# Mixture-of-experts half rewritten from dense per-expert compute to routed dispatch: slot assignment, row scatter, per-tile expert weights, gather and combine

A Trainium2 kernel in Tile, reviewed for correctness before it was run.

## The reference

~~~python
import numpy as np
import jax
import jax.numpy as jnp
def _softmax(x, axis=-1):
    return jax.nn.softmax(x, axis=axis)
def _gelu(x):
    return jax.nn.gelu(x, approximate=True)
def _silu(x):
    return jax.nn.silu(x)
def _sigmoid(x):
    return jax.nn.sigmoid(x)
def _layernorm(x, axis=-1, eps=1e-05):
    m = jnp.mean(x, axis=axis, keepdims=True)
    v = jnp.var(x, axis=axis, keepdims=True)
    return (x - m) / jnp.sqrt(v + eps)
def _scatter_add(tgt, idx, src, axis=0):
    return tgt.at[idx].add(src)
def _segment_sum(src, seg, n):
    return jax.ops.segment_sum(src, seg, n)
kernel_name = 'mk_prb_d1_jaxref_r4_178328'
def setup_inputs(seed: int=0):
    np.random.seed(seed)
    _w = jnp.asarray
    def _L0_attn_setup():
        import jax, jax.numpy as jnp
        import numpy as np
        B, T, C = (64, 64, 256)
        N_HEAD, HEAD_SIZE, KV_RANK = (16, 64, 128)
        BLOCK_SIZE = 64
        key = jax.random.key(seed)
        ks = jax.random.split(key, 5)
        HD = N_HEAD * HEAD_SIZE
        def init(k, shape):
            fan_in = shape[0]
            bound = 1.0 / np.sqrt(fan_in)
            return jax.random.uniform(k, shape, jnp.float32, -bound, bound)
        return {'x': jax.random.normal(ks[0], (B, T, C), jnp.float32), 'w_kv_down': init(ks[1], (C, KV_RANK)), 'w_kv_up': init(ks[2], (KV_RANK, 2 * HD)), 'w_q': init(ks[3], (C, HD)), 'w_out': init(ks[4], (HD, C))}
    _L0_attn_in = _L0_attn_setup()
    def _L0_ffn_setup():
        import jax, jax.numpy as jnp
        import numpy as np
        H = 256
        I = 128
        E = 8
        K = 2
        SI = I * 2
        B, S = (2, 256)
        def _mlp(x, gw, uw, dw):
            return jax.nn.silu(x @ gw.T) * (x @ uw.T) @ dw.T
        key = jax.random.key(seed)
        ks = jax.random.split(key, 9)
        s = 0.02
        return {'x': jax.random.normal(ks[0], (B, S, H), jnp.float32), 'gate_w': jax.random.normal(ks[1], (E, H), jnp.float32) * s, 'lb_bias': jnp.zeros((E,), jnp.float32), 'expert_gate_w': jax.random.normal(ks[2], (E, I, H), jnp.float32) * s, 'expert_up_w': jax.random.normal(ks[3], (E, I, H), jnp.float32) * s, 'expert_down_w': jax.random.normal(ks[4], (E, H, I), jnp.float32) * s, 'shared_gate_w': jax.random.normal(ks[5], (SI, H), jnp.float32) * s, 'shared_up_w': jax.random.normal(ks[6], (SI, H), jnp.float32) * s, 'shared_down_w': jax.random.normal(ks[7], (H, SI), jnp.float32) * s}
    _L0_ffn_in = _L0_ffn_setup()
    _d = {'L0_attn_x': _L0_attn_in['x'], 'L0_attn_w_kv_down': _L0_attn_in['w_kv_down'], 'L0_attn_w_kv_up': _L0_attn_in['w_kv_up'], 'L0_attn_w_q': _L0_attn_in['w_q'], 'L0_attn_w_out': _L0_attn_in['w_out'], 'L0_ffn_gate_w': _L0_ffn_in['gate_w'], 'L0_ffn_lb_bias': _L0_ffn_in['lb_bias'], 'L0_ffn_expert_gate_w': _L0_ffn_in['expert_gate_w'], 'L0_ffn_expert_up_w': _L0_ffn_in['expert_up_w'], 'L0_ffn_expert_down_w': _L0_ffn_in['expert_down_w'], 'L0_ffn_shared_gate_w': _L0_ffn_in['shared_gate_w'], 'L0_ffn_shared_up_w': _L0_ffn_in['shared_up_w'], 'L0_ffn_shared_down_w': _L0_ffn_in['shared_down_w']}
    _x0 = _d['L0_attn_x']
    _d['L0_attn_x'] = jax.random.normal(jax.random.fold_in(jax.random.key(seed), 1), (8, 512, 256), dtype=_x0.dtype)
    del _x0
    return _d
def reference(L0_attn_x, L0_attn_w_kv_down, L0_attn_w_kv_up, L0_attn_w_q, L0_attn_w_out, L0_ffn_gate_w, L0_ffn_lb_bias, L0_ffn_expert_gate_w, L0_ffn_expert_up_w, L0_ffn_expert_down_w, L0_ffn_shared_gate_w, L0_ffn_shared_up_w, L0_ffn_shared_down_w):
    def _L0_attn_ref(x, w_kv_down, w_kv_up, w_q, w_out):
        import jax, jax.numpy as jnp
        import numpy as np
        B, T, C = (64, 64, 256)
        N_HEAD, HEAD_SIZE, KV_RANK = (16, 64, 128)
        BLOCK_SIZE = 64
        Bx, Tx, Cx = x.shape
        HD = N_HEAD * HEAD_SIZE
        latent_kv = x @ w_kv_down
        kv = latent_kv @ w_kv_up
        k, v = (kv[..., :HD], kv[..., HD:])
        k = k.reshape(Bx, Tx, N_HEAD, HEAD_SIZE)
        v = v.reshape(Bx, Tx, N_HEAD, HEAD_SIZE)
        q = (x @ w_q).reshape(Bx, Tx, N_HEAD, HEAD_SIZE)
        scale = HEAD_SIZE ** (-0.5)
        att = jnp.einsum('bqhd,bkhd->bhqk', q, k) * scale
        causal = jnp.tril(jnp.ones((Tx, Tx), dtype=bool))
        att = jnp.where(causal, att, -jnp.inf)
        att = jax.nn.softmax(att, axis=-1)
        y = jnp.einsum('bhqk,bkhd->bqhd', att, v)
        y = y.reshape(Bx, Tx, HD)
        return y @ w_out
    def _L0_ffn_ref(x, gate_w, lb_bias, expert_gate_w, expert_up_w, expert_down_w, shared_gate_w, shared_up_w, shared_down_w):
        import jax, jax.numpy as jnp
        import numpy as np
        H = 256
        I = 128
        E = 8
        K = 2
        SI = I * 2
        B, S = (2, 256)
        def _mlp(x, gw, uw, dw):
            return jax.nn.silu(x @ gw.T) * (x @ uw.T) @ dw.T
        b, s, h = x.shape
        xf = x.reshape(-1, h)
        logits = xf @ gate_w.T + lb_bias
        scores = jax.nn.sigmoid(logits.astype(jnp.float32))
        topw, topi = jax.lax.top_k(scores, K)
        topw = (topw / (topw.sum(-1, keepdims=True) + 1e-08)).astype(x.dtype)
        out = jnp.zeros_like(xf)
        for e in range(E):
            m = topi == e
            sel = m.any(axis=-1)
            cnt = m.sum()
            wmean = (topw * m).sum() / jnp.maximum(cnt, 1).astype(topw.dtype)
            y = _mlp(xf, expert_gate_w[e], expert_up_w[e], expert_down_w[e])
            out = out + jnp.where(sel[:, None], y * wmean, jnp.zeros((), x.dtype))
        out = out.reshape(b, s, h)
        out = out + _mlp(x, shared_gate_w, shared_up_w, shared_down_w)
        return out
    x = L0_attn_x
    xn = _layernorm(x, axis=-1)
    x = x + _L0_attn_ref(xn, L0_attn_w_kv_down, L0_attn_w_kv_up, L0_attn_w_q, L0_attn_w_out) + _L0_ffn_ref(xn, L0_ffn_gate_w, L0_ffn_lb_bias, L0_ffn_expert_gate_w, L0_ffn_expert_up_w, L0_ffn_expert_down_w, L0_ffn_shared_gate_w, L0_ffn_shared_up_w, L0_ffn_shared_down_w)
    return x
_drawn_inputs = setup_inputs
def setup_inputs(seed=0):
    import zlib
    import numpy as np
    out = dict(_drawn_inputs(seed))
    spreads = {'L0_ffn_lb_bias': (0.0, 0.8)}
    factors = {'L0_attn_w_q': 32.606,
     'L0_ffn_gate_w': 7.838,
     'L0_ffn_expert_gate_w': 6.781,
     'L0_ffn_expert_up_w': 6.696,
     'L0_ffn_expert_down_w': 6.707,
     'L0_ffn_shared_gate_w': 3.38,
     'L0_ffn_shared_up_w': 3.345,
     'L0_ffn_shared_down_w': 3.349,
     'L0_attn_w_kv_down': 4.183,
     'L0_attn_w_kv_up': 3.732,
     'L0_attn_w_out': 3.748}
    for name, (base, spread) in spreads.items():
        noise = np.random.default_rng([zlib.crc32(name.encode()), seed]).standard_normal(out[name].shape)
        drawn = base * np.exp(spread * noise) if base else spread * noise
        out[name] = jnp.asarray(drawn.astype(out[name].dtype))
    for name, factor in factors.items():
        out[name] = (out[name] * factor).astype(out[name].dtype)
    return out
~~~

## The kernel before

This version passed the check below.

~~~python
from contextlib import ExitStack
import concourse.bass as bass
import concourse.tile as tile
from concourse import mybir
from concourse.bass import ds, ts
from concourse.masks import make_identity
from concourse._compat import with_exitstack
F32 = mybir.dt.float32
AF = mybir.ActivationFunctionType
ALU = mybir.AluOpType
AX = mybir.AxisListType
PSUM = bass.MemoryType.PSUM
DRAM = bass.MemoryType.DRAM
P = 128
MASKED = 1.0e30
NO_MIN = 3.0e38
@with_exitstack
def kernel_body(
    ctx: ExitStack,
    tc: tile.TileContext,
    x: bass.AP,
    w_kv_down: bass.AP,
    w_kv_up: bass.AP,
    w_q: bass.AP,
    w_out: bass.AP,
    gate_w: bass.AP,
    lb_bias: bass.AP,
    eg_w: bass.AP,
    eu_w: bass.AP,
    ed_w: bass.AP,
    sg_w: bass.AP,
    su_w: bass.AP,
    sd_w: bass.AP,
    out: bass.AP,
):
    nc = tc.nc
    B, T, C = x.shape
    NCC = C // P
    R = w_kv_down.shape[1]
    HD = w_q.shape[1]
    D = 64
    H = HD // D
    NPAIR = H // 2
    E = gate_w.shape[2]
    I = eg_w.shape[3]
    NS = sd_w.shape[1]
    NT = B * T
    NTILE = NT // P
    NQ = T // P
    VH = 8
    assert R == P and I == P and C == 256 and T == 512
    QSCALE = -(float(D) ** -0.5)
    HN = NTILE // 2
    const = ctx.enter_context(tc.tile_pool(name="const", bufs=1))
    attw = ctx.enter_context(tc.tile_pool(name="attw", bufs=1))
    big = ctx.enter_context(tc.tile_pool(name="big", bufs=1))
    rt = ctx.enter_context(tc.tile_pool(name="rt", bufs=1))
    dram = ctx.enter_context(tc.tile_pool(name="dram", bufs=1, space=DRAM))
    vp = ctx.enter_context(tc.tile_pool(name="vp", bufs=2))
    qkp = ctx.enter_context(tc.tile_pool(name="qkp", bufs=2))
    small = ctx.enter_context(tc.tile_pool(name="small", bufs=4))
    ps_big = ctx.enter_context(tc.tile_pool(name="ps_big", bufs=2, space=PSUM))
    ps_pt = ctx.enter_context(tc.tile_pool(name="ps_pt", bufs=2, space=PSUM))
    ps_mm = ctx.enter_context(tc.tile_pool(name="ps_mm", bufs=2, space=PSUM))
    xf = x.rearrange("b t c -> (b t) c")
    outf = out.rearrange("b t c -> (b t) c")
    xs = big.tile([P, NTILE, C], F32, name="xs")
    xnT = big.tile([P, NCC, NT], F32, name="xnT")
    LB = NTILE // 8
    for k in range(8):
        nc.sync.dma_start(
            xs[:, ts(k, LB), :],
            xf[ts(k, LB * P), :].rearrange("(n p) c -> p n c", p=P),
        )
    gate_sb = const.tile([P, NCC, E], F32, name="gate_sb")
    nc.scalar.dma_start(gate_sb, gate_w)
    lb_sb = const.tile([P, E], F32, name="lb_sb")
    nc.scalar.dma_start(lb_sb, lb_bias.broadcast_to([P, E]))
    ident = const.tile([P, P], F32, name="ident")
    make_identity(nc, ident)
    ones = const.tile([P, P], F32, name="ones")
    nc.gpsimd.memset(ones, 1.0)
    mask = const.tile([P, T], F32, name="mask")
    nc.gpsimd.memset(mask, 0.0)
    nc.gpsimd.affine_select(
        out=mask[:, T - P :],
        in_=mask[:, T - P :],
        compare_op=ALU.is_ge,
        fill=MASKED,
        base=0,
        pattern=[[-1, P]],
        channel_multiplier=1,
    )
    rank = const.tile([P, E], F32, name="rank")
    for e in range(E):
        nc.gpsimd.memset(rank[:, e : e + 1], float(E - e))
    ffn = ExitStack()
    ffw = ffn.enter_context(tc.tile_pool(name="ffw", bufs=1))
    hp = ffn.enter_context(tc.tile_pool(name="hp", bufs=12))
    sgp = ffn.enter_context(tc.tile_pool(name="sgp", bufs=2))
    ln = ffn.enter_context(ExitStack())
    lnp = ln.enter_context(tc.tile_pool(name="lnp", bufs=3))
    sg_sb = ffw.tile([P, NCC, NS * P], F32, name="sg_sb")
    nc.scalar.dma_start(sg_sb, sg_w)
    su_sb = ffw.tile([P, NCC, NS * P], F32, name="su_sb")
    nc.scalar.dma_start(su_sb, su_w)
    eg_sb = ffw.tile([P, NCC, E, I], F32, name="eg_sb")
    nc.scalar.dma_start(eg_sb, eg_w)
    eu_sb = ffw.tile([P, NCC, E, I], F32, name="eu_sb")
    nc.scalar.dma_start(eu_sb, eu_w)
    ed_sb = ffw.tile([P, E, C], F32, name="ed_sb")
    nc.scalar.dma_start(ed_sb, ed_w)
    sd_sb = ffw.tile([P, NS, C], F32, name="sd_sb")
    nc.scalar.dma_start(sd_sb, sd_w)
    wkd_sb = attw.tile([P, NCC, R], F32, name="wkd_sb")
    nc.sync.dma_start(wkd_sb, w_kv_down.rearrange("(c p) r -> p c r", p=P))
    wkv_sb = attw.tile([P, 2 * HD], F32, name="wkv_sb")
    nc.sync.dma_start(wkv_sb, w_kv_up)
    wq_sb = attw.tile([P, NCC, HD], F32, name="wq_sb")
    nc.sync.dma_start(wq_sb, w_q.rearrange("(c p) m -> p c m", p=P))
    wo_sb = attw.tile([P, NPAIR, C], F32, name="wo_sb")
    nc.sync.dma_start(wo_sb, w_out.rearrange("(k p) c -> p k c", p=P))
    ps_lg = ps_pt.tile([P, NTILE, E], F32, tag="pt", name="ps_lg")
    for k in range(8):
        mv = lnp.tile([P, LB, 2], F32, name="mv")
        for j in range(LB):
            st = lnp.tile([P, 6], F32, name="st")
            nc.vector.bn_stats(st, xs[:, k * LB + j, :])
            nc.vector.bn_aggr(mv[:, j, :], st)
        ve = lnp.tile([P, LB], F32, name="ve")
        nc.vector.tensor_scalar_add(ve, mv[:, :, 1], 1e-5)
        sd = lnp.tile([P, LB], F32, name="sd")
        nc.scalar.activation(sd, ve, AF.Sqrt)
        r0 = lnp.tile([P, LB], F32, name="r0")
        nc.vector.reciprocal(r0, sd)
        r2 = lnp.tile([P, LB], F32, name="r2")
        nc.vector.tensor_mul(r2, r0, r0)
        nc.vector.tensor_mul(r2, r2, ve)
        nc.vector.tensor_scalar(r2, r2, -0.5, 1.5, ALU.mult, ALU.add)
        rstd = lnp.tile([P, LB], F32, name="rstd")
        nc.vector.tensor_mul(rstd, r0, r2)
        for j2 in range(LB // 2):
            n0 = k * LB + 2 * j2
            ps_t = ps_mm.tile([P, NCC, 2 * P], F32, tag="mm", name="ps_t")
            for u in range(2):
                j = 2 * j2 + u
                xn = lnp.tile([P, C], F32, name="xn")
                nc.vector.tensor_scalar(
                    xn, xs[:, n0 + u, :], mv[:, j, 0:1], rstd[:, j : j + 1],
                    ALU.subtract, ALU.mult,
                )
                for cc in range(NCC):
                    nc.tensor.transpose(ps_t[:, cc, ts(u, P)], xn[:, ts(cc, P)], ident)
            nc.scalar.copy(xnT[:, :, ds(n0 * P, 2 * P)], ps_t)
            for u in range(2):
                n = n0 + u
                for cc in range(NCC):
                    nc.tensor.matmul(
                        ps_lg[:, n, :], xnT[:, cc, ts(n, P)], gate_sb[:, cc, :],
                        start=(cc == 0), stop=(cc == NCC - 1),
                    )
    ln.close()
    cbp = ffn.enter_context(tc.tile_pool(name="cbp", bufs=3))
    def bc_e(a):
        return a.unsqueeze(1).broadcast_to([P, NTILE, E])
    def bc_n(a):
        return a.unsqueeze(2).broadcast_to([P, NTILE, E])
    sc = rt.tile([P, NTILE, E], F32, name="sc")
    nc.vector.tensor_tensor(sc, ps_lg, bc_e(lb_sb), ALU.add)
    nc.scalar.activation(sc, sc, AF.Sigmoid)
    tmp = rt.tile([P, NTILE, E], F32, name="tmp")
    top, sel = [], []
    for k in range(2):
        m = rt.tile([P, NTILE], F32, name=f"top{k}")
        nc.vector.tensor_reduce(m, sc, AX.X, ALU.max)
        nc.vector.tensor_tensor(tmp, sc, bc_n(m), ALU.is_equal)
        nc.vector.tensor_tensor(tmp, tmp, bc_e(rank), ALU.mult)
        key = rt.tile([P, NTILE], F32, name=f"key{k}")
        nc.vector.tensor_reduce(key, tmp, AX.X, ALU.max)
        s = rt.tile([P, NTILE, E], F32, name=f"sel{k}")
        nc.vector.tensor_tensor(s, tmp, bc_n(key), ALU.is_equal)
        if k == 0:
            nc.vector.scalar_tensor_tensor(sc, s, -4.0, sc, ALU.mult, ALU.add)
        top.append(m)
        sel.append(s)
    wsum = rt.tile([P, NTILE], F32, name="wsum")
    nc.vector.tensor_tensor(wsum, top[0], top[1], ALU.add)
    nc.vector.tensor_scalar_add(wsum, wsum, 1e-8)
    nc.vector.reciprocal(wsum, wsum)
    for k in range(2):
        nc.vector.tensor_tensor(top[k], top[k], wsum, ALU.mult)
    stat = rt.tile([P, 2 * E], F32, name="stat")
    nc.vector.tensor_tensor(sc, sel[0], bc_n(top[0]), ALU.mult)
    nc.vector.tensor_tensor(tmp, sel[1], bc_n(top[1]), ALU.mult)
    nc.vector.tensor_tensor(sc, sc, tmp, ALU.add)
    nc.vector.tensor_tensor(sel[0], sel[0], sel[1], ALU.add)
    nc.vector.tensor_reduce(stat[:, 0:E], sc.rearrange("p n e -> p e n"), AX.X, ALU.add)
    nc.vector.tensor_reduce(stat[:, E:], sel[0].rearrange("p n e -> p e n"), AX.X, ALU.add)
    ps_st = ps_mm.tile([P, 2 * E], F32, tag="mm", name="ps_st")
    nc.tensor.matmul(ps_st, ones, stat, start=True, stop=True)
    cnt = rt.tile([P, E], F32, name="cnt")
    nc.vector.tensor_scalar_max(cnt, ps_st[:, E:], 1.0)
    nc.vector.reciprocal(cnt, cnt)
    wmean = rt.tile([P, E], F32, name="wmean")
    nc.vector.tensor_tensor(wmean, ps_st[:, 0:E], cnt, ALU.mult)
    coef = rt.tile([P, 2, E, HN], F32, name="coef")
    for h in range(2):
        nc.vector.tensor_tensor(
            coef[:, h],
            sel[0][:, ts(h, HN), :].rearrange("p n e -> p e n"),
            wmean.unsqueeze(2).broadcast_to([P, E, HN]),
            ALU.mult,
        )
    ps_c = ps_mm.tile([P, 2, P], F32, tag="mm", name="ps_c")
    for h in range(2):
        nc.tensor.transpose(ps_c[:, h, :], coef[:, h].rearrange("p e n -> p (e n)"), ident)
    coefT = rt.tile([P, 2, P], F32, name="coefT")
    nc.vector.tensor_copy(coefT, ps_c)
    coef_d = dram.tile([2, E, HN * P], F32, name="coef_d")
    for h in range(2):
        nc.sync.dma_start(
            coef_d[h].rearrange("e (n t) -> (e n) t", t=P), coefT[:, h, :]
        )
    def ffn_down(b, hs):
        for tt in range(NQ):
            n = b * NQ + tt
            ps_d = ps_pt.tile([P, C], F32, tag="pt", name="ps_d")
            for u, h in enumerate(hs):
                w = sd_sb[:, u, :] if u < NS else ed_sb[:, u - NS, :]
                nc.tensor.matmul(
                    ps_d, h[:, ts(tt, P)], w, start=(u == 0), stop=(u == len(hs) - 1)
                )
            nc.vector.tensor_tensor(xs[:, n, :], ps_d, xs[:, n, :], ALU.add)
    pending = None
    for b in range(B):
        hs = []
        for u in range(NS + E):
            e = u - NS
            ps_gu = ps_big.tile([P, 2, T], F32, tag="big", name="ps_gu")
            for v, (ws, we) in enumerate(((sg_sb, eg_sb), (su_sb, eu_sb))):
                for cc in range(NCC):
                    nc.tensor.matmul(
                        ps_gu[:, v, :],
                        ws[:, cc, ts(u, P)] if e < 0 else we[:, cc, e, :],
                        xnT[:, cc, ts(b, T)],
                        start=(cc == 0), stop=(cc == NCC - 1),
                    )
            sg = sgp.tile([P, T], F32, name="sg")
            nc.scalar.activation(sg, ps_gu[:, 0, :], AF.Silu)
            if e >= 0:
                cb = cbp.tile([P, T], F32, name="cb")
                row = coef_d[b * NQ // HN, e : e + 1, ds((b * NQ) % HN * P, T)]
                nc.sync.dma_start(cb, row.broadcast_to([P, T]))
                nc.gpsimd.tensor_tensor(sg, sg, cb, ALU.mult)
            h = hp.tile([P, T], F32, name="h")
            nc.vector.tensor_tensor(h, ps_gu[:, 1, :], sg, ALU.mult)
            hs.append(h)
            if u == 1 and pending is not None:
                ffn_down(*pending)
        pending = (b, hs)
    ffn_down(*pending)
    ffn.close()
    ptp = ctx.enter_context(tc.tile_pool(name="ptp", bufs=4))
    pp = ctx.enter_context(tc.tile_pool(name="pp", bufs=4))
    sump = ctx.enter_context(tc.tile_pool(name="sump", bufs=3))
    rbp = ctx.enter_context(tc.tile_pool(name="rbp", bufs=3))
    rowp = ctx.enter_context(tc.tile_pool(name="rowp", bufs=4, space=DRAM))
    ytp = ctx.enter_context(tc.tile_pool(name="ytp", bufs=NPAIR + 3))
    op = ctx.enter_context(tc.tile_pool(name="op", bufs=3))
    lats, qks, vs, pts, rss, rbs = {}, {}, {}, {}, {}, {}
    yTs: dict = {}
    def latent(b):
        ps = ps_mm.tile([P, T], F32, tag="mm", name="ps_lat")
        for cc in range(NCC):
            nc.tensor.matmul(
                ps, wkd_sb[:, cc, :], xnT[:, cc, ts(b, T)],
                start=(cc == 0), stop=(cc == NCC - 1),
            )
        lat = qkp.tile([P, T], F32, name="lat")
        nc.scalar.copy(lat, ps)
        lats[b] = lat
    def values(b, g):
        v = vp.tile([P, NQ, VH * D], F32, name="v")
        for j in range(NQ):
            ps = ps_mm.tile([P, VH * D], F32, tag="mm", name="ps_v")
            nc.tensor.matmul(
                ps,
                lats[b][:, ts(j, P)],
                wkv_sb[:, ds(HD + g * VH * D, VH * D)],
                start=True, stop=True,
            )
            nc.any.tensor_copy(v[:, j, :], ps)
        vs[b, g] = v
    def queries_keys(b, p):
        ps = ps_mm.tile([P, T], F32, tag="mm", name="ps_q")
        for cc in range(NCC):
            nc.tensor.matmul(
                ps, wq_sb[:, cc, ts(p, P)], xnT[:, cc, ts(b, T)],
                start=(cc == 0), stop=(cc == NCC - 1),
            )
        q = qkp.tile([P, T], F32, name="q")
        nc.vector.tensor_scalar_mul(q, ps, QSCALE)
        ps = ps_mm.tile([P, T], F32, tag="mm", name="ps_k")
        nc.tensor.matmul(ps, wkv_sb[:, ts(p, P)], lats[b], start=True, stop=True)
        k = qkp.tile([P, T], F32, name="k")
        nc.scalar.copy(k, ps)
        qks[b, p] = (q, k)
    def scores(b, p, i):
        q, k = qks[b, p]
        n = (i + 1) * P
        ps = ps_big.tile([P, 2, T], F32, tag="big", name="ps_s")
        for j in range(2):
            nc.tensor.matmul(
                ps[:, j, :n], q[ts(j, D), ts(i, P)], k[ts(j, D), :n],
                start=True, stop=True,
            )
        pr = pp.tile([P, 2, T], F32, name="pr")
        if i == 0:
            rss[b, p] = sump.tile([P, 2, NQ], F32, name="rs")
        rs = rss[b, p]
        for j in range(2):
            mn = small.tile([P, 1], F32, name="mn")
            nc.vector.tensor_tensor_reduce(
                out=ps[:, j, :n], in0=ps[:, j, :n], in1=mask[:, T - n :],
                scale=1.0, scalar=NO_MIN, op0=ALU.add, op1=ALU.min, accum_out=mn,
            )
            nc.scalar.activation(
                pr[:, j, :n], ps[:, j, :n], AF.Exp, bias=mn, scale=-1.0,
                accum_out=rs[:, j, i : i + 1],
            )
        if i == NQ - 1:
            inverse_sums(b, p, rs)
        return pr
    def inverse_sums(b, p, rs):
        ri = sump.tile([P, 2, NQ], F32, name="ri")
        nc.vector.reciprocal(ri, rs)
        row = rowp.tile([2, T], F32, name="row")
        nc.sync.dma_start(row.rearrange("j (i q) -> q j i", q=P), ri)
        rb = rbp.tile([P, T], F32, name="rb")
        for j in range(2):
            nc.sync.dma_start(rb[ts(j, D), :], row[j : j + 1, :].broadcast_to([D, T]))
        rbs[b, p] = rb
    def transposed(b, p, i, pr):
        n = (i + 1) * P
        if i == 0:
            pts[b, p] = [ptp.tile([P, NQ, T], F32, name="pt") for _ in range(2)]
        for j in range(2):
            ps = ps_pt.tile([P, T], F32, tag="pt", name="ps_pt")
            for c in range(i + 1):
                nc.tensor.transpose(ps[:, ts(c, P)], pr[:, j, ts(c, P)], ident)
            to = pts[b, p][j][:, : i + 1, ts(i, P)]
            of = ps[:, :n].rearrange("p (c q) -> p c q", q=P)
            if j == 0:
                nc.vector.tensor_copy(to, of)
            else:
                nc.scalar.copy(to, of)
    def weighted(b, p):
        ps = ps_mm.tile([P, T], F32, tag="mm", name="ps_y")
        for c in range(NQ):
            for j in range(2):
                h = 2 * p + j
                nc.tensor.matmul(
                    ps[ts(j, D), c * P :],
                    vs[b, h // VH][:, c, ts(h % VH, D)],
                    pts[b, p][j][:, c, c * P :],
                    start=(c == 0), stop=(c == NQ - 1),
                )
        yT = ytp.tile([P, T], F32, name="yT")
        nc.scalar.copy(yT, ps)
        nc.gpsimd.tensor_tensor(yT, yT, rbs[b, p], ALU.mult)
        yTs[b, p] = yT
    def project(b):
        for tt in range(NQ):
            n = b * NQ + tt
            ps = ps_mm.tile([P, C], F32, tag="mm", name="ps_o")
            for p in range(NPAIR):
                nc.tensor.matmul(
                    ps, yTs[b, p][:, ts(tt, P)], wo_sb[:, p, :],
                    start=(p == 0), stop=(p == NPAIR - 1),
                )
            o = op.tile([P, C], F32, name="o")
            nc.vector.tensor_tensor(o, ps, xs[:, n, :], ALU.add)
            nc.sync.dma_start(outf[ts(n, P), :], o)
    units = [(b, p, i) for b in range(B) for p in range(NPAIR) for i in range(NQ)]
    PG = VH // 2
    latent(0)
    values(0, 0)
    queries_keys(0, 0)
    LAG = 2
    probs: list = []
    PLAG = 2
    for t in range(len(units) + LAG + 1 + PLAG):
        if t < len(units):
            b, p, i = units[t]
            probs.append((b, p, i, scores(b, p, i)))
        if LAG < t <= len(units) + LAG and units[t - LAG - 1][2] == NQ - 1:
            weighted(*units[t - LAG - 1][:2])
        last = t - LAG - 1 - PLAG
        if last >= 0 and units[last][1:] == (NPAIR - 1, NQ - 1):
            project(units[last][0])
        if LAG <= t < len(units) + LAG:
            transposed(*probs.pop(0))
        if t + NQ < len(units):
            b1, p1, _ = units[t + NQ]
            if i == 0 and p1 == 0:
                latent(b1)
            if i == 1:
                queries_keys(b1, p1)
            if i == 2 and p1 % PG == 0:
                values(b1, p1 // PG)
def kernel(**inputs):
    import numpy as np
    import concourse.bacc as bacc
    from concourse.bass_utils import run_bass_kernel_spmd as run
    def chunked(w):
        w = np.moveaxis(np.asarray(w), -1, 0)
        return np.moveaxis(w.reshape(w.shape[0] // P, P, *w.shape[1:]), 0, 1)
    a = {k: np.asarray(v) for k, v in inputs.items()}
    arrays = {
        "x": a["L0_attn_x"],
        "w_kv_down": a["L0_attn_w_kv_down"],
        "w_kv_up": a["L0_attn_w_kv_up"],
        "w_q": a["L0_attn_w_q"],
        "w_out": a["L0_attn_w_out"],
        "gate_w": chunked(a["L0_ffn_gate_w"]),
        "lb_bias": a["L0_ffn_lb_bias"].reshape(1, -1),
        "eg_w": chunked(a["L0_ffn_expert_gate_w"]),
        "eu_w": chunked(a["L0_ffn_expert_up_w"]),
        "ed_w": np.transpose(a["L0_ffn_expert_down_w"], (2, 0, 1)),
        "sg_w": chunked(a["L0_ffn_shared_gate_w"]),
        "su_w": chunked(a["L0_ffn_shared_up_w"]),
        "sd_w": chunked(a["L0_ffn_shared_down_w"]),
    }
    nc = bacc.Bacc("TRN2", target_bir_lowering=False, num_devices=1)
    in_map, args = {}, []
    for name, arr in arrays.items():
        arr = np.ascontiguousarray(arr)
        in_map[f"in_{name}_dram"] = arr
        args.append(
            nc.dram_tensor(
                f"in_{name}_dram", arr.shape, mybir.dt.from_np(arr.dtype), kind="ExternalInput"
            ).ap()
        )
    shape = a["L0_attn_x"].shape
    args.append(nc.dram_tensor("out_0_dram", shape, F32, kind="ExternalOutput").ap())
    with tile.TileContext(nc) as tc:
        kernel_body(tc, *args)
    r = run(nc, [in_map], core_ids=[0])
    return r.results[0]["out_0_dram"]
~~~

## The change

The dense version ran all eight experts over all 4096 tokens and masked the results with coefficients. This version gives each of a token's two chosen experts a slot in an expert-sorted buffer. Prefix counts come from matmuls and scans, and each expert's run is padded to a whole number of 256-slot tiles. Normalised rows are scattered into the buffer, and 39 tiles are computed with weights fetched by an indirect gather. Each token then gathers its two result rows and adds them with the expert's mean weight.

~~~diff
--- before.py
+++ after.py
@@ -5,16 +5,19 @@
 from concourse.bass import ds, ts
 from concourse.masks import make_identity
 from concourse._compat import with_exitstack
 F32 = mybir.dt.float32
+I32 = mybir.dt.int32
 AF = mybir.ActivationFunctionType
 ALU = mybir.AluOpType
 AX = mybir.AxisListType
 PSUM = bass.MemoryType.PSUM
 DRAM = bass.MemoryType.DRAM
 P = 128
 MASKED = 1.0e30
 NO_MIN = 3.0e38
+TOPK = 2
+SLOTS = 256
 @with_exitstack
 def kernel_body(
     ctx: ExitStack,
     tc: tile.TileContext,
@@ -49,13 +52,14 @@
     NQ = T // P
     VH = 8
     assert R == P and I == P and C == 256 and T == 512
     QSCALE = -(float(D) ** -0.5)
-    HN = NTILE // 2
+    NET = NT * TOPK // SLOTS + E - 1
+    NU = SLOTS // P
     const = ctx.enter_context(tc.tile_pool(name="const", bufs=1))
     attw = ctx.enter_context(tc.tile_pool(name="attw", bufs=1))
     big = ctx.enter_context(tc.tile_pool(name="big", bufs=1))
-    rt = ctx.enter_context(tc.tile_pool(name="rt", bufs=1))
+    keep = ctx.enter_context(tc.tile_pool(name="keep", bufs=1))
     dram = ctx.enter_context(tc.tile_pool(name="dram", bufs=1, space=DRAM))
     vp = ctx.enter_context(tc.tile_pool(name="vp", bufs=2))
     qkp = ctx.enter_context(tc.tile_pool(name="qkp", bufs=2))
     small = ctx.enter_context(tc.tile_pool(name="small", bufs=4))
@@ -93,26 +97,46 @@
     )
     rank = const.tile([P, E], F32, name="rank")
     for e in range(E):
         nc.gpsimd.memset(rank[:, e : e + 1], float(E - e))
+    below = const.tile([P, P], F32, name="below")
+    nc.gpsimd.memset(below, 1.0)
+    nc.gpsimd.affine_select(
+        out=below, in_=below, compare_op=ALU.is_ge, fill=0.0, base=-1,
+        pattern=[[1, P]], channel_multiplier=-1,
+    )
+    count = const.tile([P, P], F32, name="count")
+    nc.gpsimd.iota(count, [[1, P]], base=0, channel_multiplier=0,
+                   allow_small_or_imprecise_dtypes=True)
+    here = const.tile([P, 1], F32, name="here")
+    nc.gpsimd.iota(here, [[1, 1]], base=0, channel_multiplier=1,
+                   allow_small_or_imprecise_dtypes=True)
     ffn = ExitStack()
+    rt = ffn.enter_context(tc.tile_pool(name="rt", bufs=1))
     ffw = ffn.enter_context(tc.tile_pool(name="ffw", bufs=1))
-    hp = ffn.enter_context(tc.tile_pool(name="hp", bufs=12))
+    hp = ffn.enter_context(tc.tile_pool(name="hp", bufs=4))
+    ep = ffn.enter_context(tc.tile_pool(name="ep", bufs=3))
     sgp = ffn.enter_context(tc.tile_pool(name="sgp", bufs=2))
     ln = ffn.enter_context(ExitStack())
     lnp = ln.enter_context(tc.tile_pool(name="lnp", bufs=3))
     sg_sb = ffw.tile([P, NCC, NS * P], F32, name="sg_sb")
     nc.scalar.dma_start(sg_sb, sg_w)
     su_sb = ffw.tile([P, NCC, NS * P], F32, name="su_sb")
     nc.scalar.dma_start(su_sb, su_w)
-    eg_sb = ffw.tile([P, NCC, E, I], F32, name="eg_sb")
-    nc.scalar.dma_start(eg_sb, eg_w)
-    eu_sb = ffw.tile([P, NCC, E, I], F32, name="eu_sb")
-    nc.scalar.dma_start(eu_sb, eu_w)
-    ed_sb = ffw.tile([P, E, C], F32, name="ed_sb")
-    nc.scalar.dma_start(ed_sb, ed_w)
     sd_sb = ffw.tile([P, NS, C], F32, name="sd_sb")
     nc.scalar.dma_start(sd_sb, sd_w)
+    WG, WU, WD, WR = 0, NCC * I, 2 * NCC * I, 2 * NCC * I + C
+    wall_d = dram.tile([E * P, WR], F32, name="wall_d")
+    for e in range(E):
+        for at, w in ((WG, eg_w), (WU, eu_w)):
+            nc.scalar.dma_start(
+                wall_d[ts(e, P), ds(at, NCC * I)].rearrange("p (c i) -> p c i", i=I),
+                w[:, :, e, :],
+            )
+        nc.scalar.dma_start(wall_d[ts(e, P), ds(WD, C)], ed_w[:, e, :])
+    xn_all = ffw.tile([P, NTILE, C], F32, name="xn_all")
+    xg_d = dram.tile([NET * SLOTS, C], F32, name="xg_d")
+    yg_d = dram.tile([NET * SLOTS, C], F32, name="yg_d")
     wkd_sb = attw.tile([P, NCC, R], F32, name="wkd_sb")
     nc.sync.dma_start(wkd_sb, w_kv_down.rearrange("(c p) r -> p c r", p=P))
     wkv_sb = attw.tile([P, 2 * HD], F32, name="wkv_sb")
     nc.sync.dma_start(wkv_sb, w_kv_up)
@@ -143,9 +167,9 @@
             n0 = k * LB + 2 * j2
             ps_t = ps_mm.tile([P, NCC, 2 * P], F32, tag="mm", name="ps_t")
             for u in range(2):
                 j = 2 * j2 + u
-                xn = lnp.tile([P, C], F32, name="xn")
+                xn = xn_all[:, n0 + u, :]
                 nc.vector.tensor_scalar(
                     xn, xs[:, n0 + u, :], mv[:, j, 0:1], rstd[:, j : j + 1],
                     ALU.subtract, ALU.mult,
                 )
@@ -159,9 +183,8 @@
                         ps_lg[:, n, :], xnT[:, cc, ts(n, P)], gate_sb[:, cc, :],
                         start=(cc == 0), stop=(cc == NCC - 1),
                     )
     ln.close()
-    cbp = ffn.enter_context(tc.tile_pool(name="cbp", bufs=3))
     def bc_e(a):
         return a.unsqueeze(1).broadcast_to([P, NTILE, E])
     def bc_n(a):
         return a.unsqueeze(2).broadcast_to([P, NTILE, E])
@@ -189,78 +212,179 @@
     nc.vector.reciprocal(wsum, wsum)
     for k in range(2):
         nc.vector.tensor_tensor(top[k], top[k], wsum, ALU.mult)
     stat = rt.tile([P, 2 * E], F32, name="stat")
+    both = rt.tile([P, NTILE, E], F32, name="both")
+    nc.vector.tensor_tensor(both, sel[0], sel[1], ALU.add)
     nc.vector.tensor_tensor(sc, sel[0], bc_n(top[0]), ALU.mult)
     nc.vector.tensor_tensor(tmp, sel[1], bc_n(top[1]), ALU.mult)
     nc.vector.tensor_tensor(sc, sc, tmp, ALU.add)
-    nc.vector.tensor_tensor(sel[0], sel[0], sel[1], ALU.add)
     nc.vector.tensor_reduce(stat[:, 0:E], sc.rearrange("p n e -> p e n"), AX.X, ALU.add)
-    nc.vector.tensor_reduce(stat[:, E:], sel[0].rearrange("p n e -> p e n"), AX.X, ALU.add)
+    nc.vector.tensor_reduce(stat[:, E:], both.rearrange("p n e -> p e n"), AX.X, ALU.add)
+    flat = both.rearrange("p n e -> p (n e)")
+    ps_tot = ps_mm.tile([P, NTILE, E], F32, tag="mm", name="ps_tot")
+    nc.tensor.matmul(ps_tot.rearrange("p n e -> p (n e)"), ones, flat, start=True, stop=True)
     ps_st = ps_mm.tile([P, 2 * E], F32, tag="mm", name="ps_st")
     nc.tensor.matmul(ps_st, ones, stat, start=True, stop=True)
+    tot = rt.tile([P, E, NTILE], F32, name="tot")
+    nc.vector.tensor_copy(tot, ps_tot.rearrange("p n e -> p e n"))
+    ps_pre = ps_mm.tile([P, NTILE, E], F32, tag="mm", name="ps_pre")
+    nc.tensor.matmul(ps_pre.rearrange("p n e -> p (n e)"), below, flat, start=True, stop=True)
     cnt = rt.tile([P, E], F32, name="cnt")
-    nc.vector.tensor_scalar_max(cnt, ps_st[:, E:], 1.0)
-    nc.vector.reciprocal(cnt, cnt)
+    nc.vector.tensor_copy(cnt, ps_st[:, E:])
+    rcnt = rt.tile([P, E], F32, name="rcnt")
+    nc.vector.tensor_scalar_max(rcnt, cnt, 1.0)
+    nc.vector.reciprocal(rcnt, rcnt)
     wmean = rt.tile([P, E], F32, name="wmean")
-    nc.vector.tensor_tensor(wmean, ps_st[:, 0:E], cnt, ALU.mult)
-    coef = rt.tile([P, 2, E, HN], F32, name="coef")
-    for h in range(2):
-        nc.vector.tensor_tensor(
-            coef[:, h],
-            sel[0][:, ts(h, HN), :].rearrange("p n e -> p e n"),
-            wmean.unsqueeze(2).broadcast_to([P, E, HN]),
-            ALU.mult,
+    nc.vector.tensor_tensor(wmean, ps_st[:, 0:E], rcnt, ALU.mult)
+    M = NT // SLOTS
+    need = rt.tile([P, E, M], F32, name="need")
+    step = rt.tile([P, M], F32, name="step")
+    nc.vector.tensor_scalar_mul(step, count[:, :M], float(SLOTS))
+    nc.vector.tensor_tensor(
+        need, cnt.unsqueeze(2).broadcast_to([P, E, M]),
+        step.unsqueeze(1).broadcast_to([P, E, M]), ALU.is_gt,
+    )
+    tiles = rt.tile([P, E], F32, name="tiles")
+    nc.vector.tensor_reduce(tiles, need, AX.X, ALU.add)
+    end = rt.tile([P, E], F32, name="end")
+    nc.vector.tensor_tensor_scan(end, ones[:, :E], tiles, 0.0, ALU.mult, ALU.add)
+    upto = rt.tile([P, E, NTILE], F32, name="upto")
+    for e in range(E):
+        nc.vector.tensor_tensor_scan(
+            upto[:, e, :], ones[:, :NTILE], tot[:, e, :], 0.0, ALU.mult, ALU.add
         )
-    ps_c = ps_mm.tile([P, 2, P], F32, tag="mm", name="ps_c")
-    for h in range(2):
-        nc.tensor.transpose(ps_c[:, h, :], coef[:, h].rearrange("p e n -> p (e n)"), ident)
-    coefT = rt.tile([P, 2, P], F32, name="coefT")
-    nc.vector.tensor_copy(coefT, ps_c)
-    coef_d = dram.tile([2, E, HN * P], F32, name="coef_d")
-    for h in range(2):
-        nc.sync.dma_start(
-            coef_d[h].rearrange("e (n t) -> (e n) t", t=P), coefT[:, h, :]
-        )
-    def ffn_down(b, hs):
+    nc.vector.tensor_tensor(upto, upto, tot, ALU.subtract)
+    first_slot = rt.tile([P, E], F32, name="first_slot")
+    nc.vector.tensor_tensor(first_slot, end, tiles, ALU.subtract)
+    nc.vector.tensor_scalar_mul(first_slot, first_slot, float(SLOTS))
+    nc.vector.tensor_tensor(
+        upto, upto, first_slot.unsqueeze(2).broadcast_to([P, E, NTILE]), ALU.add
+    )
+    slot = rt.tile([P, NTILE, E], F32, name="slot")
+    nc.vector.tensor_tensor(slot, ps_pre, upto.rearrange("p e n -> p n e"), ALU.add)
+    at = rt.tile([P, TOPK, NTILE], F32, name="at")
+    for k in range(TOPK):
+        nc.vector.tensor_tensor(tmp, sel[k], slot, ALU.mult)
+        nc.vector.tensor_reduce(at[:, k, :], tmp, AX.X, ALU.add)
+    at_i = keep.tile([P, TOPK, NTILE], I32, name="at_i")
+    nc.vector.tensor_copy(at_i, at)
+    of_t = rt.tile([P, NET, E], F32, name="of_t")
+    nc.vector.tensor_tensor(
+        of_t, count[:, :NET].unsqueeze(2).broadcast_to([P, NET, E]),
+        end.unsqueeze(1).broadcast_to([P, NET, E]), ALU.is_ge,
+    )
+    wrow = rt.tile([P, NET], F32, name="wrow")
+    nc.vector.tensor_reduce(wrow, of_t, AX.X, ALU.add)
+    nc.vector.tensor_scalar(wrow, wrow, float(E - 1), float(P), ALU.min, ALU.mult)
+    nc.vector.tensor_scalar_add(wrow, wrow, here)
+    wrow_i = rt.tile([P, NET], I32, name="wrow_i")
+    nc.vector.tensor_copy(wrow_i, wrow)
+    coef = keep.tile([P, TOPK, NTILE], F32, name="coef")
+    for k in range(TOPK):
+        nc.vector.tensor_tensor(tmp, sel[k], bc_e(wmean), ALU.mult)
+        nc.vector.tensor_reduce(coef[:, k, :], tmp, AX.X, ALU.add)
+    for n in range(NTILE):
+        for k in range(TOPK):
+            ins = nc.gpsimd.indirect_dma_start(
+                out=xg_d[:, :],
+                out_offset=bass.IndirectOffsetOnAxis(ap=at_i[:, k, n : n + 1], axis=0),
+                in_=xn_all[:, n, :],
+                in_offset=None,
+            )
+            tc.declare_no_dep(ins.ins, group="scatter", reason="rows of different slots")
+            tc.add_to_no_dep_group("scatter", ins.ins)
+    def swiglu(ps, to, width):
+        sg = sgp.tile([P, T], F32, name="sg")
+        nc.scalar.activation(sg[:, :width], ps[:, 0, :], AF.Silu)
+        nc.vector.tensor_tensor(to, ps[:, 1, :], sg[:, :width], ALU.mult)
+    def shared_down(b, hs):
         for tt in range(NQ):
             n = b * NQ + tt
             ps_d = ps_pt.tile([P, C], F32, tag="pt", name="ps_d")
             for u, h in enumerate(hs):
-                w = sd_sb[:, u, :] if u < NS else ed_sb[:, u - NS, :]
                 nc.tensor.matmul(
-                    ps_d, h[:, ts(tt, P)], w, start=(u == 0), stop=(u == len(hs) - 1)
+                    ps_d, h[:, ts(tt, P)], sd_sb[:, u, :],
+                    start=(u == 0), stop=(u == NS - 1),
                 )
             nc.vector.tensor_tensor(xs[:, n, :], ps_d, xs[:, n, :], ALU.add)
     pending = None
     for b in range(B):
         hs = []
-        for u in range(NS + E):
-            e = u - NS
+        for u in range(NS):
             ps_gu = ps_big.tile([P, 2, T], F32, tag="big", name="ps_gu")
-            for v, (ws, we) in enumerate(((sg_sb, eg_sb), (su_sb, eu_sb))):
+            for v, w in enumerate((sg_sb, su_sb)):
                 for cc in range(NCC):
                     nc.tensor.matmul(
-                        ps_gu[:, v, :],
-                        ws[:, cc, ts(u, P)] if e < 0 else we[:, cc, e, :],
-                        xnT[:, cc, ts(b, T)],
+                        ps_gu[:, v, :], w[:, cc, ts(u, P)], xnT[:, cc, ts(b, T)],
                         start=(cc == 0), stop=(cc == NCC - 1),
                     )
-            sg = sgp.tile([P, T], F32, name="sg")
-            nc.scalar.activation(sg, ps_gu[:, 0, :], AF.Silu)
-            if e >= 0:
-                cb = cbp.tile([P, T], F32, name="cb")
-                row = coef_d[b * NQ // HN, e : e + 1, ds((b * NQ) % HN * P, T)]
-                nc.sync.dma_start(cb, row.broadcast_to([P, T]))
-                nc.gpsimd.tensor_tensor(sg, sg, cb, ALU.mult)
-            h = hp.tile([P, T], F32, name="h")
-            nc.vector.tensor_tensor(h, ps_gu[:, 1, :], sg, ALU.mult)
+            h = hp.tile([P, T], F32, tag="h", name="h")
+            swiglu(ps_gu, h, T)
             hs.append(h)
-            if u == 1 and pending is not None:
-                ffn_down(*pending)
+        if pending is not None:
+            shared_down(*pending)
         pending = (b, hs)
-    ffn_down(*pending)
+    shared_down(*pending)
+    def expert_rows(t):
+        w = ep.tile([P, WR], F32, name="w")
+        nc.gpsimd.indirect_dma_start(
+            out=w[:, :],
+            out_offset=None,
+            in_=wall_d[:, :],
+            in_offset=bass.IndirectOffsetOnAxis(ap=wrow_i[:, t : t + 1], axis=0),
+        )
+        xg = ep.tile([P, NU, C], F32, name="xg")
+        nc.sync.dma_start(xg, xg_d[ts(t, SLOTS), :].rearrange("(u p) c -> p u c", p=P))
+        ps = ps_mm.tile([P, NCC, SLOTS], F32, tag="mm", name="ps_x")
+        for u in range(NU):
+            for cc in range(NCC):
+                nc.tensor.transpose(ps[:, cc, ts(u, P)], xg[:, u, ts(cc, P)], ident)
+        xgT = ep.tile([P, NCC, SLOTS], F32, name="xgT")
+        nc.scalar.copy(xgT, ps)
+        return w, xgT
+    def expert_hidden(w, xgT):
+        ps = ps_big.tile([P, 2, SLOTS], F32, tag="big", name="ps_e")
+        for v, at in enumerate((WG, WU)):
+            for cc in range(NCC):
+                nc.tensor.matmul(
+                    ps[:, v, :], w[:, ds(at + cc * I, I)], xgT[:, cc, :],
+                    start=(cc == 0), stop=(cc == NCC - 1),
+                )
+        h = hp.tile([P, SLOTS], F32, tag="h", name="he")
+        swiglu(ps, h, SLOTS)
+        return h
+    def expert_down(t, w, h):
+        ps = ps_pt.tile([P, NU, C], F32, tag="pt", name="ps_ed")
+        for u in range(NU):
+            nc.tensor.matmul(
+                ps[:, u, :], h[:, ts(u, P)], w[:, ds(WD, C)], start=True, stop=True
+            )
+        y = hp.tile([P, NU, C], F32, tag="h", name="ye")
+        nc.vector.tensor_copy(y, ps)
+        nc.sync.dma_start(yg_d[ts(t, SLOTS), :].rearrange("(u p) c -> p u c", p=P), y)
+    rows, hidden = {}, {}
+    for t in range(NET + 2):
+        if t < NET:
+            rows[t] = expert_rows(t)
+        if 1 <= t <= NET:
+            hidden[t - 1] = expert_hidden(*rows[t - 1])
+        if t >= 2:
+            expert_down(t - 2, rows.pop(t - 2)[0], hidden.pop(t - 2))
     ffn.close()
+    cmb = ctx.enter_context(tc.tile_pool(name="cmb", bufs=4))
+    for n in range(NTILE):
+        for k in range(TOPK):
+            yg = cmb.tile([P, C], F32, name="yg")
+            nc.gpsimd.indirect_dma_start(
+                out=yg[:, :],
+                out_offset=None,
+                in_=yg_d[:, :],
+                in_offset=bass.IndirectOffsetOnAxis(ap=at_i[:, k, n : n + 1], axis=0),
+            )
+            nc.vector.scalar_tensor_tensor(
+                xs[:, n, :], yg, coef[:, k, n : n + 1], xs[:, n, :], ALU.mult, ALU.add
+            )
     ptp = ctx.enter_context(tc.tile_pool(name="ptp", bufs=4))
     pp = ctx.enter_context(tc.tile_pool(name="pp", bufs=4))
     sump = ctx.enter_context(tc.tile_pool(name="sump", bufs=3))
     rbp = ctx.enter_context(tc.tile_pool(name="rbp", bufs=3))
~~~

## The check

The check is the build for the chip, then a run in the instruction-level simulator with its race detector on. The run must end, and the outputs must be finite and agree with the reference within bounds. The ways it can end:

A. it passes
B. a data race: two accesses to the same memory (SBUF, PSUM or DRAM) that nothing orders, a PSUM bank conflict among them
C. a semaphore race: a wait that different increments can meet, or an increment or clear that is not ordered with a wait and can change what the wait sees
D. deadlock or hang: instructions wait on each other for ever, whether the build finds the cycle, the simulator stops, or the run times out
E. NaN or inf turns up in an output or on the way
F. wrong values: finite, but they differ from the reference by more than the check allows
G. a read of memory that was never written or still holds another tile's data, or an access out of bounds
H. the build refuses the kernel: no space, an operand or instruction that the hardware rules do not allow, or a check of the builder such as low-precision accumulation
I. the chip stops the program with an error

## The review, before the run

**Dispatch buffer `xg_d` (highest risk).** `NET = NT * TOPK // SLOTS + E - 1` is 8192/256 + 7 = 39, so `xg_d` has 39·256 = 9984 rows. Its only writers are the 64 `indirect_dma_start` scatters, each of 128 rows to distinct slots. Exactly 8192 rows are written, and 1792 never are, whatever the routing.

These holes are the tail of each expert's last tile, plus whole tiles from `end[E-1]` up to 38. No memset or fill of `xg_d` exists.

Each `expert_rows(t)` loads all 256 rows with `nc.sync.dma_start(xg, xg_d[ts(t, SLOTS), :]...)`. Tile sees the scatter target as the whole `xg_d[:, :]`, and the build has no reason to object. In the simulator the unwritten rows hold NaN.

Next comes `nc.tensor.transpose(ps[:, cc, ts(u, P)], xg[:, u, ts(cc, P)], ident)`. The Trainium skill's page "TensorE: Matmul & The Clock Gate" describes a transpose as a matmul of the data against an identity. If it is evaluated as a sum, one NaN row gives NaN·0 in every column of its 128-token block. Real tokens beside the padding then turn NaN and reach `xs` through the combine.

If the transpose is a pure move, NaN stays in the padding columns. It still passes through `nc.scalar.copy(xgT, ps)`, the gate and up matmuls, `AF.Silu` and `yg_d`. Those rows are never gathered, so the output could be finite, but NaN would still appear on the way. Only a DRAM fill that happens to be finite would remove this.

**Scatter ordering.** `declare_no_dep` and `add_to_no_dep_group` drop WAW edges among the 64 scatters. Slots are unique, so the bytes are disjoint. The `xg` loads must still wait for all 64 scatters, not only the last. Nothing here shows how the group keeps earlier writers, so some race risk remains.

**Slot arithmetic, checked.**
- `below[p, i]` is 1 where i − p − 1 ≥ 0, so `ps_pre` counts earlier partitions exclusively.
- `upto` is an inclusive scan minus `tot`, hence exclusive over token tiles.
- `need` has M = 16 thresholds, enough for a count of 4096, so `tiles` is ceil(cnt/256).
- The sum of ceilings is at most floor((8192 + 8·255)/256) = 39, so no index leaves the buffer.
- All values stay below 2^24, so the int32 casts are exact.
- `wrow` counts the ends ≤ t, clamps at 7, then adds the partition. It matches the `wall_d` row e·128 + p.

**Weights.** `wall_d` rows hold gate, up and down at offsets 0, 256 and 512, width 768. The offsets match `w[:, ds(at + cc * I, I)]` and `w[:, ds(WD, C)]`. All 1024 rows are fully written by 24 DMAs.

**`yg_d`.** All 39 tiles are stored before the gathers, whose whole-tensor reads overlap every store. `at_i` and `coef` live in `keep`, so they survive `ffn.close()`.

**PSUM.** `ps_big` takes 4 banks and `ps_pt` and `ps_mm` 2 each, 8 in all. `ps_e` and `ps_ed` hold two groups in one bank, but the groups run one after the other, so a second start harms nothing. `ps_pre` reuses a slot after `tot` is copied out, with no cycle.

**SBUF slots.** `w` needs three live copies (t, t−1, t−2) and `ep` has three. Tag `h` needs four in the shared phase (two pending, two new) and has four; the expert phase needs no more.

**SBUF space.** The FFN phase totals about 209.6 kB per partition and the attention phase about 209.9 kB. By the same count the earlier version needed about 211.1 kB and was accepted.

**Numerics.** Selection, `wmean` and the residual match the dense form. `sel[0]` is no longer overwritten, because `both` takes the sum.

**Least trust:** the `xg` load of never-written padding rows.

Chances: A 0.20, B 0.12, C 0.01, D 0.03, E 0.49, F 0.03, G 0.07, H 0.04, I 0.01.

Forecast: E

## The result

The version produced NaN or inf.

~~~text
NonfiniteError: xg_d_179 has 22272 nan elements, 33.984375%
~~~

## The repair

A later version passed the same check. Against the failing version:

~~~diff
--- before.py
+++ after.py
@@ -136,6 +136,14 @@
     xn_all = ffw.tile([P, NTILE, C], F32, name="xn_all")
     xg_d = dram.tile([NET * SLOTS, C], F32, name="xg_d")
     yg_d = dram.tile([NET * SLOTS, C], F32, name="yg_d")
+    zero = ffw.tile([P, C], F32, name="zero")
+    nc.gpsimd.memset(zero, 0.0)
+    NZ = NET * NU // 6
+    for k in range(6):
+        nc.gpsimd.dma_start(
+            xg_d[ts(k, NZ * P), :].rearrange("(n p) c -> p n c", p=P),
+            zero.unsqueeze(1).broadcast_to([P, NZ, C]),
+        )
     wkd_sb = attw.tile([P, NCC, R], F32, name="wkd_sb")
     nc.sync.dma_start(wkd_sb, w_kv_down.rearrange("(c p) r -> p c r", p=P))
     wkv_sb = attw.tile([P, 2 * HD], F32, name="wkv_sb")
~~~

## Why

**The fault.** `xg_d = dram.tile([NET * SLOTS, C], F32, name="xg_d")` has 39 · 256 = 9984 rows. The only writers in the failing version are the indirect scatters in `for n in range(NTILE): for k in range(TOPK):`. They are 32 · 2 = 64 transfers of 128 rows each, so 8192 rows.

Each expert's run is padded to a whole number of 256-row tiles, and `NET` allows for the worst-case padding. With distinct slots, 9984 − 8192 = 1792 rows are therefore never written. They are the tail of each expert's last tile and any whole tiles past the last expert's end. Memory that was never written holds NaN in the simulator.

`expert_rows(t)` nevertheless reads every row of a tile:

`nc.sync.dma_start(xg, xg_d[ts(t, SLOTS), :].rearrange("(u p) c -> p u c", p=P))`

**The message by numbers.** 22272 elements are 33.984375% of 65536, and 65536 = 256 · 256 is exactly one tile's load from `xg_d`. The whole buffer would be 9984 · 256 = 2555904 elements. 22272 / 256 = 87, so 87 whole rows of that tile were NaN and 169 were written.

This fits the last, partly filled tile of one expert whose count is 169 modulo 256. If its slots fill from the front, the NaN rows are slots 169 to 255 of the tile. The tensor named is the DRAM buffer and the count is one load's, so the message fits a check on the data this load reads. The fault need not reach the transpose, `AF.Silu` or the output to be reported.

**The repair.** A zeroed SBUF tile is written over `xg_d` by six DMAs before the scatters. `NZ = NET * NU // 6` is 78 // 6 = 13 with no remainder, and 6 · 13 · 128 = 9984, so every row is covered. The scatters then overwrite the 8192 used rows, and the padding rows stay zero.

This is a cure and not only a silencing. A zero row stays zero through the transpose and the gate and up products. In `swiglu` the up product is zero, so `h` is zero, and the down product is zero too. Those rows of `yg_d` are never gathered, because `at_i` holds only the slots that were assigned.

The cure needs the fills to land before the scatters, and the scatters before the loads. The repaired version keeps the `declare_no_dep` and `add_to_no_dep_group` lines and the loads unchanged, and it passed with the race detector on. A fill landing late would have zeroed real rows, and a load running after the fill but before the scatters would have read zeros for them.

All the added lines belong to the fill. The diff does not touch `wall_d`, whose 1024 rows are fully written, or `yg_d`, whose 39 tiles are all stored before the gathers. Neither needs a fill.

**What is not settled.** The message names neither the tile nor the expert. It also does not show whether the NaN rows would have reached the tokens beside them: no run shows how the simulator's transpose treats NaN in a neighbouring row.

## On a chip

Possibly: on a chip the padding rows would hold whatever DRAM held before, which need not be NaN. The Trainium skill's page "TensorE: Matmul & The Clock Gate" gives the transpose as `out = in.T @ identity`; if it is evaluated as a sum, a leftover NaN or inf row would spoil real tokens of its 128-row block, and if it only moves data, the bad values would stay in rows that are never gathered. Which of the two holds, and what the leftover bytes are, nothing shown settles.

## The review in hindsight

The review was right, and it named the cause as well as the letter. The deciding step was the count: "Exactly 8192 rows are written, and 1792 never are, whatever the routing", set against a load that takes all 256 rows of every tile. Adding "No memset or fill of `xg_d` exists" closed the search for another writer.

Its account of where the NaN would show was later than what happened. It followed the values through the transpose, `AF.Silu` and `yg_d`, and weighed whether real tokens would be spoiled. The message names `xg_d` with one load's worth of elements, so that question did not decide the outcome. The review did allow for this in part, with "NaN would still appear on the way".

The suspicion about the scatter group's ordering was not the fault reported. The repaired version keeps those lines and passed with the race detector on.

## What to carry to other kernels

When a dense computation becomes a routed one with padded groups, count the rows the buffer has, the rows the scatter writes and the rows the loads read. If the loads cover the padding, something must write it first, even when no result is ever taken from it. A scatter whose target is the whole tensor did not make the build object to the unwritten rows here, so the count has to be done by hand. Check that a fill covers the buffer exactly, as 6 · 13 · 128 = 9984 does here, and that the scatters are ordered after it.
